# Gated cross-attention and a ternary feed-forward block with residual paths

A Trainium2 kernel in raw Bass, and a series of changes to it. Each change is traced through the code, then its result is given.

The kernel splits projected queries, keys and weights into high and low float32r parts, runs attention over 16 head pairs, and then a quantised feed-forward part. In the attention phase, `c_pe` fills PSUM banks 4 and 5 with score tops, banks 0 to 3 with scores, and banks 6 and 7 with value products, over a lead of 22 tops and 134 macros. `c_dve` reduces banks 4 and 5 to negated row maxima in `nmv`, folds them into `nmt`, and later normalises each block. Banks 4 and 5 are also lent to `rows`, `sums` and `project`, so each has a release semaphore, `dve_free4` or `dve_free5`, and a table, `use4` or `use5`, that counts its earlier uses. The scalar engine computes the exponentials into a ring of `NP` = 6 slots, GpSimd adds them up, and the sync engine issues the loads and stores, all ordered by explicit semaphore waits.

## The inputs

The reference program's inputs, by name, type and shape:

~~~text
x: float32 [4, 1024, 512]
ctx_2048: float32 [4, 1024, 1024]
mask_BxS2_fk1: float32 [4, 1024]
g_xattn: float32 [1]
g_ffn: float32 [1]
L0_xattn_W_src: float32 [1024, 1024]
L0_xattn_b_src: float32 [1024]
L0_xattn_W_tgt: float32 [512, 512]
L0_xattn_b_tgt: float32 [512]
L0_xattn_W_out: float32 [512, 1024]
L0_xattn_b_out: float32 [512]
L0_ffn_w1: float32 [2048, 512]
L0_ffn_conv_w: float32 [2048, 1, 3]
L0_ffn_conv_b: float32 [2048]
L0_ffn_w2: float32 [512, 2048]
~~~

## The kernel

This version passes the check below. Parts that the changes do not touch are left out, as marked.

~~~python
from contextlib import ExitStack
import concourse.bass as bass
from concourse import mybir
F32 = mybir.dt.float32
F32R = mybir.dt.float32r
BF16 = mybir.dt.bfloat16
ALU = mybir.AluOpType
ACT = mybir.ActivationFunctionType
AX = mybir.AxisListType
P = 128
B, S, D, SRC = 4, 1024, 512, 1024
H, HD = 8, 64
HID = 2048
NT = S // P
KD, KS, KH = D // P, SRC // P, HID // P
CH = 512
NCH = B * S // CH
CT = CH // P
PAIRS = H // 2
MAGIC = 12582912.0
MASKED = -(2.0 ** 120)
LN_EPS = 1e-5
ds = bass.ds
NP = 6
def flamingo_gated_block(nc, x, ctxT, mask, mask_cols, g_x, g_f, wsT, bk_cols, b_v, wtT, bq_cols, woT, b_out,
                         w1T, conv_w, conv_b, w2T, ident_d, sum_d, ones_d, out):
    kd = nc.dram_tensor("k_split", (B * PAIRS, 2, P, S), F32).ap()
    qd = nc.dram_tensor("q_split", (B * PAIRS, 2, P, S), F32).ap()
    vd = nc.dram_tensor("v_full", (B * S, D), F32).ap()
    md = nc.dram_tensor("row_max", (B * PAIRS, 16, 2, P), F32).ap()
    base_d = nc.dram_tensor("base", (B * S, D), F32).ap()
    x2_d = nc.dram_tensor("x2", (B * S, D), F32).ap()
    w1q_d = nc.dram_tensor("w1_ternary", (D, HID), BF16).ap()
    w2q_d = nc.dram_tensor("w2_ternary", (HID, D), BF16).ap()
    with ExitStack() as ctx:
        used = {"at": 16512}
        def sb(name, shape, dt):
            size = 2 if dt == BF16 else 4
            for n in shape[1:]:
                size *= n
            t = nc.alloc_sbuf_tensor_at(name, shape, dt, offset=used["at"])
            used["at"] += (size + 31) // 32 * 32
            return t
        def sem(name):
            return ctx.enter_context(nc.semaphore(name))
        ps = ctx.enter_context(nc.psum_tensor("ps", [P, 8, 512], F32))
# ... lines 47 to 64 left out
        PERSIST = used["at"]
        wsh = sb("wsh", [P, KS, 2 * D], F32R)
        wsl = sb("wsl", [P, KS, 2 * D], F32R)
        WSTAGE = used["at"]
# ... lines 69 to 74 left out
        TOP_AB = used["at"]
# ... lines 76 to 87 left out
        TOP_A = used["at"]
        CRAW = (229344 - 4 * KS * CH) // 32 * 32
# ... lines 90 to 94 left out
        CHL = used["at"]
        chl = sb("chl", [P, 2, KS, CH], F32R)
        CHUNK_END = used["at"]
# ... lines 98 to 107 left out
        TOP_W = used["at"]
        SLOT = 4 * KS * CH
        VV = CHL + 4 * KD * CH
# ... lines 111 to 125 left out
        zr = sb("zr", [P, 16], F32)
        assert used["at"] <= CHL + SLOT
        used["at"] = CHL + SLOT
        bx = sb("bx", [P, NT, D], F32)
        XN = used["at"]
        qk_slots = []
        for i in (2, 0, 1):
            qk_slots.append((i, sb(f"qh{i}", [P, S], F32R), sb(f"kh{i}", [P, S], F32R)))
        qk_slots.sort(key=lambda t: t[0])
        qh, kh = [t[1] for t in qk_slots], [t[2] for t in qk_slots]
        zt = sb("zt", [P, CH], F32)
        rb = sb("rb", [P, CH], F32)
        junk = sb("junk", [P, 2, CH], BF16)
        nmt = sb("nmt", [P, P], F32)
        assert used["at"] <= 229344
        D_SMALL = XN + 4 * NT * D + 8 * S
        used["at"] = TOP_W
        hT = sb("hT", [P, NT, HID], F32)
        xi = sb("xi", [P, NT, D], BF16)
        DIAG = used["at"]
        diag = sb("diag", [P, NT, P], F32)
        assert used["at"] <= TOP_AB + SLOT
        used["at"] = DIAG - 2 * NT * D
        h_third = sb("h_third", [P, S], F32)
        last_tap = [sb("last_tap0", [P, S], F32), sb("last_tap1", [P, S], F32)]
# ... lines 151 to 217 left out
        sp_mcol = sem("sp_mcol")
        sp_max_out = sem("sp_max_out")
        sp_maug = [sem(f"sp_maug{i}") for i in range(2)]
        sp_bx = sem("sp_bx")
        sp_x2_out = sem("sp_x2_out")
        sp_ffw = sem("sp_ffw")
        pool_zero = sem("pool_zero")
        pool_acc = sem("pool_acc")
        dve_mbias = sem("dve_mbias")
        dve_free4 = sem("dve_free4")
        dve_free5 = sem("dve_free5")
        dve_nm = sem("dve_nm")
        dve_inv = sem("dve_inv")
        dve_un = sem("dve_un")
        dve_ul = sem("dve_ul")
        act_p = sem("act_p")
        act_uh = sem("act_uh")
        pe_mx = sem("pe_mx")
        pe_mt = sem("pe_mt")
        pe_st = sem("pe_st")
        pe_pv = sem("pe_pv")
        pe_z = sem("pe_z")
        pe_y = sem("pe_y")
        sp_xn_in = sem("sp_xn_in")
        sp_x2_in = sem("sp_x2_in")
        sp_out = sem("sp_out")
        sp_tick = sem("sp_tick")
        dve_tick = sem("dve_tick")
# ... lines 246 to 257 left out
        AF_DVE = {name: i + 1 for i, name in enumerate([f"stat{j}" for j in range(CT)] + [f"aggr{j}" for j in range(CT)] + ["rstd"]
                                                       + [f"ln{j}" for j in range(CT)])}
        AF_DVE_N = len(AF_DVE)
        A_DVE = {}
# ... lines 262 to 267 left out
        A_DVE_N = n
        A_ACT = {name: i + 1 for i, name in enumerate([f"th{k}" for k in range(KD)] + [f"qh{m}" for m in range(PAIRS)])}
        A_ACT_N = len(A_ACT)
        B_DVE = {}
# ... lines 272 to 277 left out
        B_DVE_N = n
        B_ACT = {name: i + 1 for i, name in enumerate([f"kh{m}" for m in range(PAIRS)]
                                                      + [f"vh{j}" for j in range(CT)])}
        B_ACT_N = len(B_ACT)
        NG, UNITS, LEAD = B * PAIRS, 16 * B * PAIRS, 22
        LAST = 2 * NG - 1
        ZBLK = {4 * blk + 6: blk for blk in range(LAST)} | {4 * LAST + 5: LAST}
        TURNS = {8 * g - 3: g for g in range(1, NG)}
        YS = {32 * (b + 1) + i: [(b, i)] for b in range(B - 1) for i in range(NT)}
        for i, s in enumerate((128, 128, 129, 129, 132, 132, 133, 133)):
            YS.setdefault(s, []).append((B - 1, i))
        MACROS = 134
# ... lines 290 to 297 left out
                if n < UNITS:
                    use4["a", n], use5["b", n] = len(use4), len(use5)
            if s - 1 in ZBLK:
                inv["r", ZBLK[s - 1]] = len(inv) + 1
                inv["t", ZBLK[s - 1]] = len(inv) + 1
            if s in TURNS:
                use4["t", TURNS[s]] = len(use4)
                inv["row", TURNS[s]] = len(inv) + 1
            if s in ZBLK:
                use4["z", ZBLK[s]] = len(use4)
            for b, i in YS.get(s, ()):
                use5["y", b, i] = len(use5)
        def heads(n):
            of_both = (0, dve_free4, use4["a", n]), (1, dve_free5, use5["b", n])
            return of_both[::-1] if (n - LEAD) // 2 in YS else of_both
        def added(u):
            return 7 * (u // NT) + max(1, u % NT)
        def counts(names):
            return {name: i + 1 for i, name in enumerate(names)}, len(names)
        LN_DVE, LN_DVE_N = counts([f"stat{i}" for i in range(NT)] + [f"aggr{i}" for i in range(NT)] + ["rstd"]
                                  + [f"ln{i}" for i in range(NT)] + [f"am{i}" for i in range(NT)]
                                  + ["amc", "rec", "asc", "adq", "diag"]
                                  + [f"{w}{i}" for i in range(NT) for w in ("xr", "xi")])
        LN_ACT, LN_ACT_N = counts(["std", "row"] + [f"xT{i}" for i in range(NT // 2)])
        D_DVE, D_DVE_N = counts(["g0", "g1"]
                                + [f"{w}{j + 2 * (w == 'g') - 2 * (w == 'hmax')}" for j in range(KH) for w in ("g", "c0", "hmax")
                                   if not (w == "g" and j + 2 >= KH) and not (w == "hmax" and j < 2)]
# ... lines 325 to 327 left out
        D_ACT, D_ACT_N = counts(["c1_0", "c2_0", "c1_1", "c2_1"]
# ... lines 329 to 346 left out
        N_SPLIT = len(splits)
        N_FAST = 4
        POOL_B, POOL_ALL = 2 * KS, 2 * (N_SPLIT - N_FAST)
        def stage(i, like):
            t = wstage[:, i % 2, :]
            return t.rearrange("p (k o) -> p k o", k=2) if len(like.shape) == 3 else t
        @block.sync
        def _(sp):
            def load_x(c, slot):
                sp.dma_start(xa[:, slot], x[ds(c * CH, CH), :].rearrange("(j p) d -> p j d", p=P)).then_inc(sp_xa[slot], 16)
            def load_split(i):
                if 2 <= i < N_FAST + 2:
                    sp.wait_ge(dve_wl, i - 1)
                elif i >= 2:
                    sp.wait_ge(pool_split, 2 * (i - 1 - N_FAST))
                sp.dma_start(stage(i, splits[i][0]), splits[i][0]).then_inc(sp_wstage[i % 2], 16)
# ... lines 363 to 379 left out
            def a_stores(b, half):
                c = b * 2 + half
                for m in range(PAIRS):
                    sl = m % 2
                    sp.wait_ge(act_a, c * A_ACT_N + A_ACT[f"qh{m}"])
                    sp.wait_ge(dve_a, c * A_DVE_N + A_DVE[f"ql{m}"])
                    for w, t in ((0, kqh), (1, kql)):
                        sp.dma_start(qd[b * PAIRS + m, w, :, half * CH:(half + 1) * CH], t[:, sl, :].bitcast(F32)).then_inc(sp_q_out[sl], 16)
                sp.wait_ge(dve_a, c * A_DVE_N + A_DVE[f"base{CT - 1}"])
            def a_loads(b, half):
                c = b * 2 + half
                if half == 0:
                    sp.dma_start(maskb[:], mask[ds(b, 1), 0:CH].broadcast_to([P, CH])).then_inc(sp_maska, 16)
                else:
                    sp.dma_start(maskb[:], mask[ds(b, 1), CH:S].broadcast_to([P, CH])).then_inc(sp_maska, 16)
                for i, src in enumerate((w1_flat, w2_flat)):
                    sp.dma_start(wraw[:, i, :], src[ds(c * P, P), :]).then_inc(sp_wraw, 16)
# ... lines 397 to 411 left out
            def load_craw(b, half):
                sp.dma_start(craw[:], ctxT[ds(b, 1), :, half * CH:(half + 1) * CH].rearrange("a (k p) s -> p (a k) s", p=P)).then_inc(sp_craw, 16)
            def load_maskb(b, half):
                sp.dma_start(maskb[:], mask[ds(b, 1), half * CH:(half + 1) * CH].broadcast_to([P, CH])).then_inc(sp_maskk, 16)
            def load_wraw(c):
                for i, src in enumerate((w1_flat, w2_flat)):
                    sp.dma_start(wraw[:, i, :], src[ds(c * P, P), :]).then_inc(sp_wraw2, 16)
            def load_qk(g):
                sp.dma_start(qh[g % 3][:].bitcast(F32), qd[g, 0]).then_inc(sp_qk[g % 3], 16)
                sp.dma_start(kh[g % 3][:].bitcast(F32), kd[g, 0]).then_inc(sp_qk[g % 3], 16)
            def load_lo(g):
                sp.dma_start(ql[:, g % 2, :].bitcast(F32), qd[g, 1]).then_inc(sp_lo[g % 2], 16)
                sp.dma_start(kl[:, g % 2, :].bitcast(F32), kd[g, 1]).then_inc(sp_lo[g % 2], 16)
            def load_vv(g):
                b, m = g // PAIRS, g % PAIRS
                sp.dma_start(vv[:, g % 2], vd[b * S:(b + 1) * S, m * P:(m + 1) * P].rearrange("(j p) d -> p j d", p=P)).then_inc(sp_vv[g % 2], 16)
            def load_mrow(b):
                sp.dma_start(mbias[:, b % 2, :], mask[b:b + 1, :].broadcast_to([P, S])).then_inc(sp_mrow[b % 2], 16)
            def max_rows(g):
                sp.wait_ge(dve_free4, use4["t", g] + 1)
                sp.dma_start(md[g], mt[:].bitcast(F32)).then_inc(sp_max_out, 16)
                sp.wait_ge(sp_max_out, 16 * (g + 1))
                for e in range(2):
                    sp.dma_start(maug[64 * e:64 * e + 2, g % 2, :].bitcast(F32).rearrange("w (i t) -> w i t", t=P),
                                 md[g, 8 * e:8 * e + 8].rearrange("i w t -> w i t")).then_inc(sp_maug[g % 2], 16)
            def b_chunk(b, half, last):
                c = b * 2 + half
                if not last:
                    sp.wait_ge(dve_cl, c * KS + 2 * KS)
                    sp.sem_inc(sp_tick, 1)
                    load_craw(b + 1, half)
                for m in range(PAIRS):
# ... lines 444 to 490 left out
            sp.wait_ge(pe_bv, NCH * CT + 8)
            sp.wait_ge(dve_b, NCH * B_DVE_N)
            load_mrow(0)
            sp.dma_start(mcol[:], mask_cols).then_inc(sp_mcol, 16)
            load_lo(0)
            load_vv(0)
            sp.dma_start(bx[:], base_d[0:S, :].rearrange("(j p) d -> p j d", p=P)).then_inc(sp_bx, 16)
            sp.dma_start(w1q[:], w1q_d.rearrange("(k p) o -> p k o", p=P)).then_inc(sp_ffw, 16)
            sp.dma_start(w2q[:], w2q_d.rearrange("(k p) o -> p k o", p=P)).then_inc(sp_ffw, 16)
            sp.wait_ge(pool_zero, 4)
            max_rows(0)
            def store_x2(b):
                sp.wait_ge(dve_free5, use5["y", b, NT - 1] + 1)
                sp.dma_start(x2_d[b * S:(b + 1) * S, :].rearrange("(j p) d -> p j d", p=P), bx[:]).then_inc(sp_x2_out, 16)
            def load_xn(b):
                sp.dma_start(xn[:], x2_d[ds(b * S, S), :].rearrange("(j p) d -> p j d", p=P)).then_inc(sp_xn_in, 16)
            for g in range(NG):
                b = g // PAIRS
                if g:
                    sp.wait_ge(pe_st, 16 * g)
                if g + 2 < NG:
                    load_qk(g + 2)
                if g + 1 < NG:
                    load_lo(g + 1)
                    if g:
                        sp.wait_ge(pe_pv, 16 * g)
                    load_vv(g + 1)
                if g % PAIRS == 0 and b + 1 < B:
                    if b:
                        sp.wait_ge(dve_free5, use5["b", 64 * b - 1] + 1)
                        sp.wait_ge(dve_free4, use4["a", 64 * b - 1] + 1)
                    load_mrow(b + 1)
                if g % PAIRS == 1 and b:
# ... lines 524 to 532 left out
            def store_load(b):
                sp.wait_ge(sp_out, 16 * b + 16)
                sp.sem_inc(sp_tick, 1)
                sp.dma_start(x2[:], x2_d[ds(b * S, S), :].rearrange("(j p) d -> p j d", p=P)).then_inc(sp_x2_in, 16)
            def store(b):
                sp.wait_ge(dve_d, b * D_DVE_N + D_DVE_N)
                sp.sem_inc(sp_tick, 1)
                sp.dma_start(out[ds(b * S, S), :].rearrange("(j p) d -> p j d", p=P), x2[:]).then_inc(sp_out, 16)
# ... lines 541 to 551 left out
        def _(pool):
            for i in range(N_FAST, N_SPLIT):
# ... lines 554 to 556 left out
                pool.wait_ge(pool_split, 2 * (i - N_FAST) + 1)
                nc.gpsimd.tensor_tensor(lo, stage(i, hi), hi.bitcast(F32), ALU.subtract).then_inc(pool_split, 1)
            pool.wait_ge(dve_b, NCH * B_DVE_N)
            pool.wait_ge(pe_bv, NCH * CT + 8)
# ... lines 561 to 571 left out
            for blk in range(2 * NG):
                for j in range(1, NT):
# ... lines 574 to 578 left out
                    else:
                        pool.wait_ge(pool_acc, 7 * blk + j - 1)
                        first = acc[:, blk % 2, :]
                    nc.gpsimd.tensor_tensor(acc[:, blk % 2, :], first, pr[:, (8 * blk + j) % NP, :], ALU.add).then_inc(pool_acc, 1)
            with pool.Fori(0, B) as b:
                for j in range(KH):
                    pool.wait_ge(act_d, b * D_ACT_N + D_ACT[f"c2_{j}"])
                    nc.gpsimd.tensor_tensor(h[j % 3], h[j % 3], last_tap[j % 2][:], ALU.add).then_inc(pool_tap, 1)
        def c_act(act):
            def exp(u):
                blk, j = u // NT, u % NT
                act.wait_ge(pe_st, u + 1)
                if u >= NP:
                    act.wait_ge(pe_pv, u - NP + 1)
                    act.wait_ge(pool_acc, added(u - NP))
                act.activation(pr[:, u % NP, :], ps[:, 2 * (u % 2):2 * (u % 2) + 2, :].rearrange("p a t -> p (a t)"), ACT.Exp,
                               bias=mcol[:, (u // 64) * NT + j:(u // 64) * NT + j + 1], scale=1.0 / HD ** 0.5).then_inc(act_p, 1)
            def upper(blk):
                b, m, t = blk // 8, blk % 8 // 2, blk % 2
                act.wait_ge(dve_un, blk + 1)
                if b:
                    act.wait_ge(pe_y, 8 * (b - 1) + 4 * t + 4)
                act.activation(uh[:, m, t * CH:(t + 1) * CH], un[:, blk % 2, :], ACT.Copy).then_inc(act_uh, 1)
# ... lines 602 to 609 left out
        def _(act):
            def std(c):
                act.wait_ge(dve_af, c * AF_DVE_N + AF_DVE[f"aggr{CT - 1}"])
                act.activation(rstd[:, 0, :], mv[:, :, 1], ACT.Sqrt, bias=eps).then_inc(act_std, 1)
# ... lines 614 to 630 left out
            def weight_hi(i):
                act.wait_ge(sp_wstage[i % 2], 16 * (i // 2 + 1))
                act.activation(splits[i][1], stage(i, splits[i][1]), ACT.Copy).then_inc(act_wh, 1)
# ... lines 634 to 645 left out
            def split_hi(c, slot):
                act.wait_ge(sp_craw, c * 16 + 16)
                act.wait_ge(pe_bv, c * CT + 4)
                for k in range(KS):
                    act.activation(chh[:, slot, k, :], craw[:, k, :], ACT.Copy).then_inc(act_ch, 1)
# ... lines 651 to 676 left out
            def ln_std(b):
                act.wait_ge(dve_ln, b * LN_DVE_N + LN_DVE[f"aggr{NT - 1}"])
                act.activation(rs2[:, 0, :], mv2[:, :, 1], ACT.Sqrt, bias=eps).then_inc(act_ln, 1)
            def ln_row(b):
                act.wait_ge(pe_row, b + 1)
                act.activation(row[:], ps[:, 2:4, :].rearrange("p a t -> p (a t)"), ACT.Copy).then_inc(act_ln, 1)
            def ln_turned(b, u):
                act.wait_ge(pe_xt, b * (NT // 2) + u + 1)
                act.activation(xiT[:, :, u * 2 * P:(u + 1) * 2 * P].rearrange("p k (j t) -> p j k t", j=2),
                               ps[:, 2 + u % 2, :].bitcast(BF16).rearrange("p (j k t) -> p j k t", k=KD, j=2), ACT.Copy).then_inc(act_ln, 1)
            def ffn(b, nxt):
                dn, an = b * D_DVE_N, b * D_ACT_N
                def taps(j):
                    act.wait_ge(dve_d, dn + D_DVE[f"g{j}"])
                    if j >= 3:
                        act.wait_ge(pe_ct, b * KH + j - 2)
                    act.activation(h[j % 3], gp[:, j % 3, 1:S + 1], ACT.Identity, bias=convb[:, j:j + 1],
                                   scale=convw[:, j, 1:2]).then_inc(act_d, 1)
                    if j >= 2:
                        act.wait_ge(pool_tap, b * KH + j - 1)
                    act.activation(last_tap[j % 2][:], gp[:, j % 3, 2:S + 2], ACT.Copy, scale=convw[:, j, 2:3]).then_inc(act_d, 1)
                def integers(i):
                    if i == 0:
# ... lines 700 to 746 left out
        def ln_stat(dve, b, i):
            if i == 0:
                dve.wait_ge(sp_xn_in, b * 16 + 16)
            dve.bn_stats(st2[:, i, :], xn[:, i, :]).then_inc(dve_ln, 1)
        def ln_steps(dve, b):
            n0 = b * LN_DVE_N
            def done(name):
                dve.wait_ge(dve_ln, n0 + LN_DVE[name])
            def stats(i0):
                for i in range(i0, i0 + 4):
                    ln_stat(dve, b, i)
            def aggregate():
                for i in range(NT):
                    done(f"stat{i}")
                    dve.sem_inc(dve_tick, 1)
                    dve.bn_aggr(mv2[:, i, :], st2[:, i, :]).then_inc(dve_ln, 1)
            def normal():
                dve.wait_ge(act_ln, b * LN_ACT_N + LN_ACT["std"])
                dve.reciprocal(rs2[:, 1, :], rs2[:, 0, :]).then_inc(dve_ln, 1)
                done("rstd")
                for i in range(NT):
                    dve.tensor_scalar(xn[:, i, :], xn[:, i, :], mv2[:, i, 0:1], rs2[:, 1, i:i + 1], ALU.subtract, ALU.mult).then_inc(dve_ln, 1)
            def maxes(i0):
                for i in range(i0, i0 + 4):
                    done(f"ln{i}")
                    dve.tensor_reduce(amax[:, i:i + 1], xn[:, i, :], AX.X, ALU.max, apply_absolute_value=True).then_inc(dve_ln, 1)
            def scales():
# ... lines 774 to 777 left out
                done("rec")
                dve.tensor_scalar(asc[:], asc[:], 127.0, None, ALU.mult).then_inc(dve_ln, 1)
                dve.tensor_scalar(adq[:], amax[:], deq1, None, ALU.mult).then_inc(dve_ln, 1)
                done("adq")
                dve.tensor_tensor(diag[:], ident[:].unsqueeze(1).broadcast_to([P, NT, P]),
                                  adq[:].unsqueeze(2).broadcast_to([P, NT, P]), ALU.mult).then_inc(dve_ln, 1)
            def integers(i0):
                for i in range(i0, i0 + 4):
                    dve.tensor_scalar(xn[:, i, :], xn[:, i, :], asc[:, i:i + 1], MAGIC, ALU.mult, ALU.add).then_inc(dve_ln, 1)
                    done(f"xr{i}")
                    dve.tensor_scalar(xi[:, i, :], xn[:, i, :], MAGIC, None, ALU.subtract).then_inc(dve_ln, 1)
            return [lambda: stats(0), lambda: stats(4), aggregate, normal, lambda: maxes(0),
                    lambda: (maxes(4), scales()), lambda: integers(0), lambda: integers(4)]
        def c_dve(dve):
            def tops(n):
                g, i, kk = n // 16, n % 16 // 2, n % 2
                b = g // PAIRS
                if n % 64 == 0 and b:
                    bias(b)
                if n % 16 == 0 and g:
                    dve.wait_ge(dve_nm, g)
                for e, free, use in heads(n):
                    dve.wait_ge(pe_mx, n + 1)
                    c = (8 * e + i) * 2 + kk
                    dve.tensor_tensor_reduce(out=junk[:, e, :], in0=ps[:, 4 + e, :], in1=mbias[:, b % 2, kk * CH:(kk + 1) * CH], scale=-1.0,
                                             scalar=3.0e38, op0=ALU.add, op1=ALU.min, accum_out=nmv[:, c:c + 1]).then_inc(free, 1)
                if n % 16 == 15:
                    dve.wait_ge(dve_free4, use4["a", n] + 1)
                    dve.wait_ge(dve_free5, use5["b", n] + 1)
                    if g:
                        dve.wait_ge(pe_mt, g)
                    dve.tensor_reduce(nmt[:, 0:16], nmv[:].rearrange("p (c k) -> p c k", k=2), AX.X, ALU.min).then_inc(dve_nm, 1)
            def bias(b):
                dve.wait_ge(sp_mrow[b % 2], 16 * (b // 2 + 1))
                dve.tensor_scalar(mbias[:, b % 2, :], mbias[:, b % 2, :], 0.0, MASKED, ALU.is_equal, ALU.mult).then_inc(dve_mbias, 1)
                dve.wait_ge(dve_mbias, b + 1 + (b > 0))
            def rows(g):
                dve.wait_ge(pe_mt, g + 1)
                if g:
                    dve.wait_ge(sp_max_out, 16 * g)
                dve.tensor_copy(mt[:, 0, :], ps[0:16, 4, 0:P]).then_inc(dve_inv, 1)
                dve.wait_ge(dve_inv, inv["row", g])
                dve.tensor_tensor(mt[:, 1, :], ps[0:16, 4, 0:P], mt[:, 0, :].bitcast(F32), ALU.subtract).then_inc(dve_free4, 1)
            def sums(blk):
                dve.wait_ge(pe_z, blk + 1)
                dve.transpose(zt[:], ps[:, 4, :]).then_inc(dve_free4, 1)
            def inverse(blk):
                dve.wait_ge(dve_free4, use4["z", blk] + 1)
                dve.reciprocal(zr[:], zt[:].rearrange("p (a r) -> p a r", r=32)[:, :, 0]).then_inc(dve_inv, 1)
                dve.wait_ge(dve_inv, inv["r", blk])
                dve.transpose(rb[:].rearrange("p (a r) -> p a r", r=32), zr[:].unsqueeze(2).broadcast_to([P, 16, 32])).then_inc(dve_inv, 1)
            def normal(blk):
                dve.wait_ge(dve_inv, inv["t", blk])
                dve.wait_ge(pe_pv, 8 * blk + 8)
                if blk >= 2:
                    dve.wait_ge(dve_ul, blk - 1)
                dve.tensor_tensor(un[:, blk % 2, :], ps[:, 6 + blk % 2, :], rb[:], ALU.mult).then_inc(dve_un, 1)
            def lower(blk):
                m, t = blk % 8 // 2, blk % 2
                dve.wait_ge(act_uh, blk + 1)
                dve.tensor_tensor(ul[:, m, t * CH:(t + 1) * CH], un[:, blk % 2, :], uh[:, m, t * CH:(t + 1) * CH].bitcast(F32),
                                  ALU.subtract).then_inc(dve_ul, 1)
            def finish(b, i):
                if i == 0:
                    dve.wait_ge(sp_bx, 16 * (b + 1))
                dve.wait_ge(pe_y, b * NT + i + 1)
                dve.scalar_tensor_tensor(out=bx[:, i, :], in0=ps[:, 5, :], scalar=gate_x, in1=bx[:, i, :],
                                         op0=ALU.mult, op1=ALU.add).then_inc(dve_free5, 1)
            bias(0)
            dve.wait_ge(sp_mcol, 16)
            dve.tensor_scalar(mcol[:], mcol[:], 0.0, MASKED, ALU.is_equal, ALU.mult).then_inc(dve_mbias, 1)
            dve.wait_ge(pool_zero, 4)
            for n in range(16):
                tops(n)
            rows(0)
            for n in range(16, LEAD):
                tops(n)
            for s in range(MACROS):
                for a in range(2):
                    n = 2 * s + LEAD + a
# ... lines 858 to 873 left out
        def _(dve):
            dve.memset(eps, LN_EPS).then_inc(dve_const, 1)
            def norm(b, slot):
# ... lines 877 to 890 left out
                for j in range(CT):
                    dve.tensor_scalar(lna[:, j, :], xa[:, slot, j, :], mv[:, j, 0:1], rstd[:, 1, j:j + 1],
                                      ALU.subtract, ALU.mult).then_inc(dve_af, 1)
            def weight_lo(i):
                dve.wait_ge(act_wh, i + 1)
                dve.tensor_tensor(splits[i][2], stage(i, splits[i][1]), splits[i][1].bitcast(F32), ALU.subtract).then_inc(dve_wl, 1)
            def a_chunk(b, slot, first, last):
                c = b * 2 + slot
                dn, an = c * A_DVE_N, c * A_ACT_N
                for k in range(KD):
                    dve.wait_ge(act_a, an + A_ACT[f"th{k}"])
                    dve.tensor_tensor(ltl[:, k, :], ps[:, k, :], lth[:, k, :].bitcast(F32), ALU.subtract).then_inc(dve_a, 1)
                if first:
                    for i in range(N_FAST // 2, N_FAST):
                        weight_lo(i)
                    dve.wait_ge(act_const, 1)
                    dve.wait_ge(sp_const, 128)
                    dve.tensor_scalar(bo[:], bo[:], gate_x, None, ALU.mult).then_inc(dve_const, 1)
                    dve.wait_ge(dve_const, 2)
                for j in range(CT):
                    dve.tensor_tensor(xa[:, slot, j, :], xa[:, slot, j, :], bo[:], ALU.add).then_inc(dve_a, 1)
                if not last:
                    norm(b + slot, 1 - slot)
# ... lines 914 to 918 left out
                for m in range(PAIRS):
# ... lines 920 to 922 left out
                    dve.scalar_tensor_tensor(out=kq[:, m % 2, :], in0=ps[:, 4 + m, :], scalar=bq[:, m:m + 1], in1=maskb[:],
                                             op0=ALU.add, op1=ALU.mult).then_inc(dve_a, 1)
                    dve.wait_ge(act_a, an + A_ACT[f"qh{m}"])
                    dve.wait_ge(dve_a, dn + A_DVE[f"q{m}"])
                    dve.tensor_tensor(kql[:, m % 2, :], kq[:, m % 2, :], kqh[:, m % 2, :].bitcast(F32), ALU.subtract).then_inc(dve_a, 1)
                if not last:
                    dve.wait_ge(pe_at, c * KD + 2 * KD)
                for j in range(CT):
                    dve.wait_ge(pe_ab, c * CT + CT + j + 1)
                    dve.wait_ge(dve_a, dn + A_DVE[f"xb{j}"])
                    dve.scalar_tensor_tensor(out=lna[:, j, :], in0=ps[:, 4 + j, :], scalar=gate_x, in1=xa[:, slot, j, :],
                                             op0=ALU.mult, op1=ALU.add).then_inc(dve_a, 1)
            dve.sem_inc(sp_base_out, 16)
            norm(0, 0)
# ... lines 937 to 946 left out
            def split_lo(c, slot):
                for k in range(KS):
                    dve.wait_ge(act_ch, c * KS + k + 1)
                    dve.tensor_tensor(chl[:, slot, k, :], craw[:, k, :], chh[:, slot, k, :].bitcast(F32), ALU.subtract).then_inc(dve_cl, 1)
            def b_chunk(b, half, last):
                c = b * 2 + half
# ... lines 953 to 956 left out
                for m in range(PAIRS):
# ... lines 958 to 960 left out
                    dve.scalar_tensor_tensor(out=kq[:, m % 2, :], in0=ps[:, m, :], scalar=bk[:, m:m + 1], in1=maskb[:],
                                             op0=ALU.add, op1=ALU.mult).then_inc(dve_b, 1)
                    dve.wait_ge(act_b, an + B_ACT[f"kh{m}"])
                    dve.wait_ge(dve_b, dn + B_DVE[f"k{m}"])
                    dve.tensor_tensor(kql[:, m % 2, :], kq[:, m % 2, :], kqh[:, m % 2, :].bitcast(F32), ALU.subtract).then_inc(dve_b, 1)
                for j in range(CT):
                    dve.wait_ge(pe_bv, c * CT + 8 + j + 1)
                    if j:
                        dve.wait_ge(act_b, an + B_ACT[f"vh{j - 1}"])
                    dve.tensor_tensor(vf[:], ps[:, 4 + j, :], bv[:], ALU.add).then_inc(dve_b, 1)
                    if j % 2 == 0:
                        ternary(c, j // 2)
            def ternary(c, i):
                if i == 0:
                    dve.wait_ge(sp_wraw2, c * 32 + 32)
                    dve.wait_ge(sp_wq_out, c * 32 + 16)
                dve.tensor_scalar(wraw[:, i, :], wraw[:, i, :], wscale[:, i:i + 1], MAGIC, ALU.mult, ALU.add).then_inc(dve_b, 1)
                dve.wait_ge(dve_b, c * B_DVE_N + B_DVE[f"wr{i}"])
                dve.tensor_scalar(wraw[:, i, :], wraw[:, i, :], MAGIC + 1.0, MAGIC - 1.0, ALU.min, ALU.max).then_inc(dve_b, 1)
                dve.wait_ge(dve_b, c * B_DVE_N + B_DVE[f"wc{i}"])
                dve.tensor_scalar(wtb[:, i, :], wraw[:, i, :], MAGIC, None, ALU.subtract).then_inc(dve_b, 1)
            dve.wait_ge(dve_a, NCH * A_DVE_N)
            split_lo(0, 0)
            N = 1.0 / (D * HID)
            dve.tensor_reduce(wmean, wabs[:], AX.X, ALU.add).then_inc(dve_const, 1)
            dve.wait_ge(pe_wsum, 1)
            dve.tensor_scalar(wmean, ps[:, 7, 0:2], N, 1e-5, ALU.mult, ALU.max).then_inc(dve_const, 1)
            dve.wait_ge(dve_const, 4)
            dve.reciprocal(wscale, wmean).then_inc(dve_const, 1)
            dve.tensor_scalar(deq1, wmean[:, 0:1], 1.0 / 127.0, None, ALU.mult).then_inc(dve_const, 1)
            dve.tensor_scalar(deq2, wmean[:, 1:2], gate_f, 1.0 / 127.0, ALU.mult, ALU.mult).then_inc(dve_const, 1)
            dve.wait_ge(dve_const, 7)
            dve.wait_ge(sp_bconst, 32)
# ... lines 994 to 999 left out
            def ffn(b, nxt):
                dn, an = b * D_DVE_N, b * D_ACT_N
                def done(name):
                    dve.wait_ge(dve_d, dn + D_DVE[name])
                def scaled(j):
                    dve.wait_ge(pe_h, b * KH + j + 1)
                    if j >= 3:
                        done(f"c0{j - 3}")
                    dve.tensor_tensor(gp[:, j % 3, 1:S + 1], ps[:, 2 * (j % 2):2 * (j % 2) + 2, :].rearrange("p a t -> p (a t)"),
                                      row[:], ALU.mult).then_inc(dve_d, 1)
                def biggest(j):
                    dve.wait_ge(act_d, an + D_ACT[f"silu{j}"])
                    dve.tensor_reduce(hmax[:, j, :], hT[:, :, j * P:(j + 1) * P], AX.X, ALU.max, apply_absolute_value=True).then_inc(dve_d, 1)
                def round_up(i):
                    if i == 0:
                        for cols in (slice(0, HID // 2), slice(HID // 2, HID)):
                            dve.tensor_scalar(hT[:, 0, cols], hT[:, 0, cols], hsc[:, 0:1], MAGIC, ALU.mult, ALU.add).then_inc(dve_d, 1)
                        return
                    dve.tensor_scalar(hT[:, i, :], hT[:, i, :], hsc[:, i:i + 1], MAGIC, ALU.mult, ALU.add).then_inc(dve_d, 1)
                dve.wait_ge(act_ln, b * LN_ACT_N + LN_ACT["row"])
                scaled(0)
                scaled(1)
                for j in range(KH):
# ... lines 1023 to 1025 left out
                    dve.scalar_tensor_tensor(out=h[j % 3], in0=gp[:, j % 3, 0:S], scalar=convw[:, j, 0:1], in1=h[j % 3],
                                             op0=ALU.mult, op1=ALU.add).then_inc(dve_d, 1)
                    if j >= 2:
                        biggest(j - 2)
# ... lines 1030 to 1037 left out
                done("hrec")
                dve.tensor_scalar(hsc[:], hsc[:], 127.0, None, ALU.mult).then_inc(dve_d, 1)
                dve.tensor_scalar(hdq[:], hm[:], deq2, None, ALU.mult).then_inc(dve_d, 1)
                done("hdq")
                for i in range(3):
# ... lines 1043 to 1047 left out
                for i in range(NT):
# ... lines 1049 to 1053 left out
                    dve.scalar_tensor_tensor(out=x2[:, i, :], in0=ps[:, i % 2, :], scalar=hdq[:, i:i + 1], in1=x2[:, i, :],
                                             op0=ALU.mult, op1=ALU.add).then_inc(dve_d, 1)
            for step in ln_steps(dve, 0):
                step()
# ... lines 1058 to 1063 left out
        def split_mm(pe, acc, lhs, rhs, n):
            for k in range(n):
                (lh, ll), (rh, rl) = lhs(k), rhs(k)
                pe.matmul(acc, lh, rh, start=k == 0, stop=False)
                pe.matmul(acc, lh, rl, start=False, stop=False)
                last = pe.matmul(acc, ll, rh, start=False, stop=k == n - 1)
            return last
        def ln_row(pe, b):
            pe.wait_ge(dve_ln, b * LN_DVE_N + LN_DVE["diag"])
            for t in range(2):
                last = pe.matmul(ps[:, 2 + t, :], ones[:], diag[:, 4 * t:4 * t + 4, :], start=True, stop=True)
            last.then_inc(pe_row, 1)
        def c_pe(pe):
            def tops(n):
                g, i, kk = n // 16, n % 16 // 2, n % 2
                if n % 16 == 0:
                    pe.wait_ge(sp_qk[g % 3], 32 * (g // 3 + 1))
                for e, free, use in heads(n):
                    if use:
                        pe.wait_ge(free, use)
                    last = pe.matmul(ps[:, 4 + e, :], qh[g % 3][64 * e:64 * e + 64, i * P:(i + 1) * P],
                                     kh[g % 3][64 * e:64 * e + 64, kk * CH:(kk + 1) * CH], start=True, stop=True)
                last.then_inc(pe_mx, 1)
            def score(u):
                g, t, j = u // 16, u % 16 // 8, u % 8
                if u % 16 == 0:
                    pe.wait_ge(sp_lo[g % 2], 32 * (g // 2 + 1))
                    pe.wait_ge(sp_maug[g % 2], 32 * (g // 2 + 1))
                if u >= 2:
                    pe.wait_ge(act_p, u - 1)
                keys, tokens = slice(j * P, (j + 1) * P), slice(t * CH, (t + 1) * CH)
                terms = ((kh[g % 3][:, keys], qh[g % 3][:, tokens]), (kl[:, g % 2, keys], qh[g % 3][:, tokens]),
                         (kh[g % 3][:, keys], ql[:, g % 2, tokens]), (aug1[:], maug[:, g % 2, tokens]))
                for w, (of_keys, of_tokens) in enumerate(terms):
                    for e in range(2):
                        last = pe.matmul(ps[:, 2 * (u % 2) + e, :], of_keys[64 * e:64 * e + 64, :], of_tokens[64 * e:64 * e + 64, :],
                                         start=w == 0, stop=w == 3)
                last.then_inc(pe_st, 1)
            def product(u):
                g, blk, j = u // 16, u // 8, u % 8
                if u % 16 == 0:
                    pe.wait_ge(sp_vv[g % 2], 16 * (g // 2 + 1))
                if j == 0 and blk >= 2:
                    pe.wait_ge(dve_un, blk - 1)
                pe.wait_ge(act_p, u + 1)
                for e in range(2):
                    last = pe.matmul(ps[64 * e:64 * e + 64, 6 + blk % 2, :], vv[:, g % 2, j, 64 * e:64 * e + 64],
                                     pr[:, u % NP, e * CH:(e + 1) * CH], start=j == 0, stop=j == NT - 1)
                last.then_inc(pe_pv, 1)
            def rows(g):
                pe.wait_ge(dve_nm, g + 1)
                pe.wait_ge(dve_free4, use4["t", g])
                pe.transpose(ps[:, 4, 0:P], nmt[:], ident[:]).then_inc(pe_mt, 1)
            def sums(blk):
                pe.wait_ge(pool_acc, 7 * (blk + 1))
                pe.wait_ge(dve_free4, use4["z", blk])
                for e in range(2):
                    last = pe.matmul(ps[64 * e:64 * e + 64, 4, :], ones[:, 0:HD], acc[:, blk % 2, e * CH:(e + 1) * CH], start=True, stop=True)
                last.then_inc(pe_z, 1)
            def project(b, i):
                pe.wait_ge(dve_ul, 8 * b + 7 + i // 4)
                pe.wait_ge(dve_free5, use5["y", b, i])
                split_mm(pe, ps[:, 5, :], lambda k: (uh[:, k, i * P:(i + 1) * P], ul[:, k, i * P:(i + 1) * P]),
                         lambda k: (wo2h[:, k, :], wo2l[:, k, :]), KD).then_inc(pe_y, 1)
            pe.wait_ge(pool_split, POOL_ALL)
            pe.wait_ge(dve_b, NCH * B_DVE_N)
            pe.wait_ge(pool_zero, 4)
            for n in range(16):
                tops(n)
            rows(0)
            for n in range(16, LEAD):
                tops(n)
            for s in range(MACROS):
                for a in range(2):
                    if 2 * s + a < UNITS:
                        score(2 * s + a)
                    if a == 0 and 2 * s + LEAD < UNITS:
                        tops(2 * s + LEAD)
                for a in range(2):
                    if 0 <= 2 * s - 2 + a < UNITS:
                        product(2 * s - 2 + a)
                    if a == 0 and 2 * s + LEAD + 1 < UNITS:
                        tops(2 * s + LEAD + 1)
                if s in TURNS:
                    rows(TURNS[s])
                if s in ZBLK:
                    sums(ZBLK[s])
                for b, i in YS.get(s, ()):
                    project(b, i)
        @block.tensor
        def _(pe):
            def turn(c):
                pe.wait_ge(dve_af, c * AF_DVE_N + AF_DVE_N)
                for k in range(KD):
                    for j in range(CT):
                        last = pe.transpose(ps[:, k, j * P:(j + 1) * P], lna[:, j, k * P:(k + 1) * P], ident[:])
                    last.then_inc(pe_at, 1)
# ... lines 1161 to 1197 left out
                    def rhs(k):
                        if first and m == 0:
                            pe.wait_ge(dve_cl, k + 1)
                        return chh[:, half, k, :], chl[:, half, k, :]
# ... lines 1202 to 1230 left out
            def ffn(b, nxt):
                dn, an = b * D_DVE_N, b * D_ACT_N
                def first(j):
                    if j >= 2:
                        pe.wait_ge(dve_d, dn + D_DVE[f"g{j - 2}"])
                    for t in range(2):
                        for k in range(KD):
                            last = pe.matmul(ps[:, 2 * (j % 2) + t, :], w1q[:, k, j * P:(j + 1) * P], xiT[:, k, t * 512:(t + 1) * 512],
                                             start=k == 0, stop=k == KD - 1)
                    last.then_inc(pe_h, 1)
# ... lines 1241 to 1267 left out
                for i in range(NT):
                    if i + 1 < NT and i:
                        turn_h(i + 1)
                    pe.wait_ge(act_d, an + D_ACT[f"hT{i}" if i else "hTa0"])
                    if i >= 2:
                        pe.wait_ge(dve_d, dn + D_DVE[f"o{i - 2}"])
# ... lines 1274 to 1292 left out
_INS = ["x", "ctxT", "mask", "mask_cols", "g_x", "g_f", "wsT", "bk_cols", "b_v", "wtT", "bq_cols", "woT", "b_out",
        "w1T", "conv_w", "conv_b", "w2T", "ident", "sumid", "ones"]
def kernel(**inputs):
# ... lines 1296 to 1300 left out
    def cols(v):
        return v.reshape(-1, P).T
# ... lines 1303 to 1326 left out
    for name in _INS:
        v = np.ascontiguousarray(arrays[name])
        feed[f"in_{name}"] = v
        args.append(nc.dram_tensor(f"in_{name}", v.shape, mybir.dt.from_np(v.dtype), kind="ExternalInput").ap())
    out = nc.dram_tensor("out_0", (B * S, D), F32, kind="ExternalOutput").ap()
# ... lines 1332 to 1335 left out
~~~

## The check

Each version is built for the chip and then run in the instruction-level simulator with its race detector on. The run must end, and the outputs must be finite and agree with the reference within bounds. A version can fail by a data race (a PSUM bank conflict among them), a semaphore race, a deadlock, NaN or inf, wrong values, a read of memory that it has not written, or a refusal by the build. The simulator fills memory that was never written with NaN and refuses most reads of bytes that still belong to an earlier tile.

## Change 1, to the kernel above

~~~diff
--- before.py
+++ after.py
@@ -794,9 +794,7 @@
                 b = g // PAIRS
                 if n % 64 == 0 and b:
                     bias(b)
-                if n % 16 == 0 and g:
-                    dve.wait_ge(dve_nm, g)
-                for e, free, use in heads(n):
+                for e, free, use in ((0, dve_free4, use4["a", n]), (1, dve_free5, use5["b", n])):
                     dve.wait_ge(pe_mx, n + 1)
                     c = (8 * e + i) * 2 + kk
                     dve.tensor_tensor_reduce(out=junk[:, e, :], in0=ps[:, 4 + e, :], in1=mbias[:, b % 2, kk * CH:(kk + 1) * CH], scale=-1.0,
~~~

In `c_dve`, `tops` drops its wait on `dve_nm` at the start of each later group and reads banks 4 and 5 in a fixed order, while `c_pe` keeps `heads(n)`. Two things are to be checked: whether every write of `nmv` for a new group is ordered after the `tensor_reduce` that reads it into `nmt`, and whether `pe_mx` covers both banks before `c_dve` reads either.

`nmv` has 32 columns, and `c = (8 * e + i) * 2 + kk` makes each group of 16 values of `n` rewrite all of them. Group 1 ends at `n` = 31, where the `tensor_reduce` reads the columns and raises `dve_nm` to 2. At `n` = 32 column 0 is written behind `dve.wait_ge(pe_mx, n + 1)`, a count of 33. In `c_pe`, `tops(32)` waits on `dve_free4` and `dve_free5`, whose last counted increments belong to the two reductions of `n` = 31. `rows(1)` does wait for `dve_nm` at 2, but it stands behind `tops(33)`, which itself needs bank 4 released at `n` = 32. No wait places the write after the read, and the Trainium skill's "VectorE: DVE Perf Modes" says that the flush between Vector instructions is not a data-visibility fence.

`pe_mx` rises on `last`, the second matmul of each `n`, and matmuls complete in program order. Both banks are full before either read. The unordered rewrite of `nmv` is a data race.

Verdict: it fails with a data race.

Result: the version failed with a data race.

~~~text
RaceCondition: Single-core race (core 0)
WRITE(nmv_102) without proper synchronization with prior op READ(nmv_102) which is DVE instruction #633, but this WRITE is only synchronized with DVE instructions through #632.
Prior Instruction I-5091 : DVE TensorReduce wait:S[pe_mt]>=1 out=[dt.float32@nmt_116_set:[[128, 128], [1, 16]]] in=[dt.float32@nmv_102_set:[[32, 128], [2, 16], [1, 2]]] op=AluOpType.min axis=AxisListType.X  update:S[dve_nm]++1
[cut]
~~~

## Change 2, to the kernel above

~~~diff
--- before.py
+++ after.py
@@ -135,7 +135,7 @@
         qh, kh = [t[1] for t in qk_slots], [t[2] for t in qk_slots]
         zt = sb("zt", [P, CH], F32)
         rb = sb("rb", [P, CH], F32)
-        junk = sb("junk", [P, 2, CH], BF16)
+        junk = sb("junk", [P, CH], F32)
         nmt = sb("nmt", [P, P], F32)
         assert used["at"] <= 229344
         D_SMALL = XN + 4 * NT * D + 8 * S
@@ -227,9 +227,11 @@
         dve_free4 = sem("dve_free4")
         dve_free5 = sem("dve_free5")
         dve_nm = sem("dve_nm")
+        dve_mt = sem("dve_mt")
         dve_inv = sem("dve_inv")
         dve_un = sem("dve_un")
         dve_ul = sem("dve_ul")
+        dve_x2 = sem("dve_x2")
         act_p = sem("act_p")
         act_uh = sem("act_uh")
         pe_mx = sem("pe_mx")
@@ -307,9 +309,6 @@
                 use4["z", ZBLK[s]] = len(use4)
             for b, i in YS.get(s, ()):
                 use5["y", b, i] = len(use5)
-        def heads(n):
-            of_both = (0, dve_free4, use4["a", n]), (1, dve_free5, use5["b", n])
-            return of_both[::-1] if (n - LEAD) // 2 in YS else of_both
         def added(u):
             return 7 * (u // NT) + max(1, u % NT)
         def counts(names):
@@ -428,7 +427,7 @@
             def load_mrow(b):
                 sp.dma_start(mbias[:, b % 2, :], mask[b:b + 1, :].broadcast_to([P, S])).then_inc(sp_mrow[b % 2], 16)
             def max_rows(g):
-                sp.wait_ge(dve_free4, use4["t", g] + 1)
+                sp.wait_ge(dve_mt, g + 1)
                 sp.dma_start(md[g], mt[:].bitcast(F32)).then_inc(sp_max_out, 16)
                 sp.wait_ge(sp_max_out, 16 * (g + 1))
                 for e in range(2):
@@ -500,7 +499,7 @@
             sp.wait_ge(pool_zero, 4)
             max_rows(0)
             def store_x2(b):
-                sp.wait_ge(dve_free5, use5["y", b, NT - 1] + 1)
+                sp.wait_ge(dve_x2, (b + 1) * NT)
                 sp.dma_start(x2_d[b * S:(b + 1) * S, :].rearrange("(j p) d -> p j d", p=P), bx[:]).then_inc(sp_x2_out, 16)
             def load_xn(b):
                 sp.dma_start(xn[:], x2_d[ds(b * S, S), :].rearrange("(j p) d -> p j d", p=P)).then_inc(sp_xn_in, 16)
@@ -794,12 +793,10 @@
                 b = g // PAIRS
                 if n % 64 == 0 and b:
                     bias(b)
-                if n % 16 == 0 and g:
-                    dve.wait_ge(dve_nm, g)
-                for e, free, use in heads(n):
+                for e, free, use in ((0, dve_free4, use4["a", n]), (1, dve_free5, use5["b", n])):
                     dve.wait_ge(pe_mx, n + 1)
                     c = (8 * e + i) * 2 + kk
-                    dve.tensor_tensor_reduce(out=junk[:, e, :], in0=ps[:, 4 + e, :], in1=mbias[:, b % 2, kk * CH:(kk + 1) * CH], scale=-1.0,
+                    dve.tensor_tensor_reduce(out=junk[:], in0=ps[:, 4 + e, :], in1=mbias[:, b % 2, kk * CH:(kk + 1) * CH], scale=-1.0,
                                              scalar=3.0e38, op0=ALU.add, op1=ALU.min, accum_out=nmv[:, c:c + 1]).then_inc(free, 1)
                 if n % 16 == 15:
                     dve.wait_ge(dve_free4, use4["a", n] + 1)
@@ -817,7 +814,8 @@
                     dve.wait_ge(sp_max_out, 16 * g)
                 dve.tensor_copy(mt[:, 0, :], ps[0:16, 4, 0:P]).then_inc(dve_inv, 1)
                 dve.wait_ge(dve_inv, inv["row", g])
-                dve.tensor_tensor(mt[:, 1, :], ps[0:16, 4, 0:P], mt[:, 0, :].bitcast(F32), ALU.subtract).then_inc(dve_free4, 1)
+                dve.tensor_tensor(mt[:, 1, :], ps[0:16, 4, 0:P], mt[:, 0, :].bitcast(F32), ALU.subtract).then_inc(dve_mt, 1)
+                dve.sem_inc(dve_free4, 1)
             def sums(blk):
                 dve.wait_ge(pe_z, blk + 1)
                 dve.transpose(zt[:], ps[:, 4, :]).then_inc(dve_free4, 1)
@@ -842,7 +840,8 @@
                     dve.wait_ge(sp_bx, 16 * (b + 1))
                 dve.wait_ge(pe_y, b * NT + i + 1)
                 dve.scalar_tensor_tensor(out=bx[:, i, :], in0=ps[:, 5, :], scalar=gate_x, in1=bx[:, i, :],
-                                         op0=ALU.mult, op1=ALU.add).then_inc(dve_free5, 1)
+                                         op0=ALU.mult, op1=ALU.add).then_inc(dve_x2, 1)
+                dve.sem_inc(dve_free5, 1)
             bias(0)
             dve.wait_ge(sp_mcol, 16)
             dve.tensor_scalar(mcol[:], mcol[:], 0.0, MASKED, ALU.is_equal, ALU.mult).then_inc(dve_mbias, 1)
@@ -1078,7 +1077,7 @@
                 g, i, kk = n // 16, n % 16 // 2, n % 2
                 if n % 16 == 0:
                     pe.wait_ge(sp_qk[g % 3], 32 * (g // 3 + 1))
-                for e, free, use in heads(n):
+                for e, free, use in ((0, dve_free4, use4["a", n]), (1, dve_free5, use5["b", n])):
                     if use:
                         pe.wait_ge(free, use)
                     last = pe.matmul(ps[:, 4 + e, :], qh[g % 3][64 * e:64 * e + 64, i * P:(i + 1) * P],
@@ -1135,15 +1134,14 @@
                 tops(n)
             for s in range(MACROS):
                 for a in range(2):
-                    if 2 * s + a < UNITS:
-                        score(2 * s + a)
-                    if a == 0 and 2 * s + LEAD < UNITS:
-                        tops(2 * s + LEAD)
-                for a in range(2):
-                    if 0 <= 2 * s - 2 + a < UNITS:
-                        product(2 * s - 2 + a)
-                    if a == 0 and 2 * s + LEAD + 1 < UNITS:
-                        tops(2 * s + LEAD + 1)
+                    u, n = 2 * s + a, 2 * s + LEAD + a
+                    if u < UNITS:
+                        score(u)
+                    if n < UNITS:
+                        tops(n)
+                for u in (2 * s - 2, 2 * s - 1):
+                    if 0 <= u < UNITS:
+                        product(u)
                 if s in TURNS:
                     rows(TURNS[s])
                 if s in ZBLK:
~~~

The change makes `junk` one shared F32 row, drops `heads` and the `dve_nm` wait, regroups the tensor-engine loop, and adds `dve_mt` and `dve_x2` beside separate `sem_inc` calls. Two things are to be checked: whether `dve_free4` and `dve_free5` rise only after `rows` and `finish` have read their `ps` banks, and whether `nmv` is rewritten only after its `tensor_reduce` has read it.

In `rows` the subtraction that reads `ps[0:16, 4, 0:P]` now raises `dve_mt`, and `dve.sem_inc(dve_free4, 1)` follows as its own instruction. "PSUM — Partial Sum Buffer" of the Trainium skill says that semaphore ops run on the sequencer, which waits for earlier instructions to be dispatched, not completed. Bank 4 can be released to `tops(16)` during that read; `finish` has the same fault with `dve_free5`.

For `nmv`, `n` = 32 rewrites column 0 with no wait on `dve_nm`, while the `tensor_reduce` of `n` = 31 reads it: a further fault.

Both come after `n` = 0. There the two heads write all 512 columns of `junk[:]` behind the same `dve.wait_ge(pe_mx, n + 1)`, a count of 1. `tops(0)` in `c_pe` raises that count before either reduction starts, so it says nothing about the first one's completion. The two writes race. The minima leave through `accum_out` to columns 0 and 16, which this overwrite does not touch; the pair still breaks the check's race rule.

Verdict: it fails with a data race.

Result: the version failed with a data race.

~~~text
RaceCondition: Single-core race (core 0)
WRITE(junk_115) without proper synchronization with prior op WRITE(junk_115) which is DVE instruction #502, but this WRITE is only synchronized with DVE instructions through #500.
Prior Instruction I-4954 : DVE TENSOR_TENSOR_REDUCE_ADD_MIN wait:S[pe_mx]>=1 out=[dt.float32@junk_115_set:[[512, 128], [1, 512]], dt.float32@nmv_102_set:[[32, 128], [1, 1]]] in=[dt.float32@ps_set+2048:[[4096, 128], [1, 512]], dt.float32@mbias_99_set:[[2048, 128], [1, 512]], 300000000000000000000000000000000000000, -1] isa_opcode=174 verify=True op_name=TENSOR_TENSOR_REDUCE_ADD_MIN rd1_en=True subdim=0 shape=CustomDveShape.TTSS imm2=0.0 row=1 perf_max=0 stateful=False 
[cut]
~~~

## Change 3, to the kernel above

~~~diff
--- before.py
+++ after.py
@@ -796,7 +796,7 @@
                     bias(b)
                 if n % 16 == 0 and g:
                     dve.wait_ge(dve_nm, g)
-                for e, free, use in heads(n):
+                for e, free, use in ((0, dve_free4, use4["a", n]), (1, dve_free5, use5["b", n])):
                     dve.wait_ge(pe_mx, n + 1)
                     c = (8 * e + i) * 2 + kk
                     dve.tensor_tensor_reduce(out=junk[:, e, :], in0=ps[:, 4 + e, :], in1=mbias[:, b % 2, kk * CH:(kk + 1) * CH], scale=-1.0,
@@ -1078,7 +1078,7 @@
                 g, i, kk = n // 16, n % 16 // 2, n % 2
                 if n % 16 == 0:
                     pe.wait_ge(sp_qk[g % 3], 32 * (g // 3 + 1))
-                for e, free, use in heads(n):
+                for e, free, use in ((0, dve_free4, use4["a", n]), (1, dve_free5, use5["b", n])):
                     if use:
                         pe.wait_ge(free, use)
                     last = pe.matmul(ps[:, 4 + e, :], qh[g % 3][64 * e:64 * e + 64, i * P:(i + 1) * P],
@@ -1135,15 +1135,14 @@
                 tops(n)
             for s in range(MACROS):
                 for a in range(2):
-                    if 2 * s + a < UNITS:
-                        score(2 * s + a)
-                    if a == 0 and 2 * s + LEAD < UNITS:
-                        tops(2 * s + LEAD)
-                for a in range(2):
-                    if 0 <= 2 * s - 2 + a < UNITS:
-                        product(2 * s - 2 + a)
-                    if a == 0 and 2 * s + LEAD + 1 < UNITS:
-                        tops(2 * s + LEAD + 1)
+                    u, n = 2 * s + a, 2 * s + LEAD + a
+                    if u < UNITS:
+                        score(u)
+                    if n < UNITS:
+                        tops(n)
+                for u in (2 * s - 2, 2 * s - 1):
+                    if 0 <= u < UNITS:
+                        product(u)
                 if s in TURNS:
                     rows(TURNS[s])
                 if s in ZBLK:
~~~

Both `tops` functions now take banks 4 and 5 in a fixed order, and the tensor engine issues both `score` and `tops` pairs of a macro before its two `product` calls. Two things are to be checked: whether no `tops` wait on `dve_free4` or `dve_free5` depends on a `product` now issued later, and whether the `use4` and `use5` counts still match the order of bank uses.

Macro `s` now issues `score(2s)`, `tops(2s+22)`, `score(2s+1)`, `tops(2s+23)`, then `product(2s-2)` and `product(2s-1)`. The one call that moved ahead of a product is `tops(2s+23)`. Its `n` is odd, so it skips `sp_qk` and waits for the reductions of `n` = 2s+22. On the vector engine `normal(blk)` waits for `product(8*blk+7)`, issued in macro 4*blk+4, and it first waits for `inverse(blk)`, which follows `sums(blk)` of macro 4*blk+6 (129 for the last block). On the scalar engine `exp(2s+4)` is the first to need `product(2s-2)`, and its score belongs to macro s+2. No circle closes.

`score` writes banks 0 to 3 and `product` banks 6 and 7, so banks 4 and 5 keep the order tops, `rows`, `sums`, `project` in which `use4` and `use5` are filled. Each bank has its own table, so visiting 4 before 5 alters no number. `use5["y", 0, 0]` is one above `use5["b", 87]`, and `tops(88)` waits for one more, the read in `finish(0, 0)`. Every overwrite stays behind its reader.

Verdict: it passes the check.

Result: the version passed the check.

## Change 4, to the kernel above

~~~diff
--- before.py
+++ after.py
@@ -307,9 +307,6 @@
                 use4["z", ZBLK[s]] = len(use4)
             for b, i in YS.get(s, ()):
                 use5["y", b, i] = len(use5)
-        def heads(n):
-            of_both = (0, dve_free4, use4["a", n]), (1, dve_free5, use5["b", n])
-            return of_both[::-1] if (n - LEAD) // 2 in YS else of_both
         def added(u):
             return 7 * (u // NT) + max(1, u % NT)
         def counts(names):
@@ -796,7 +793,7 @@
                     bias(b)
                 if n % 16 == 0 and g:
                     dve.wait_ge(dve_nm, g)
-                for e, free, use in heads(n):
+                for e, free, use in ((0, dve_free4, use4["a", n]), (1, dve_free5, use5["b", n])):
                     dve.wait_ge(pe_mx, n + 1)
                     c = (8 * e + i) * 2 + kk
                     dve.tensor_tensor_reduce(out=junk[:, e, :], in0=ps[:, 4 + e, :], in1=mbias[:, b % 2, kk * CH:(kk + 1) * CH], scale=-1.0,
@@ -1078,7 +1075,7 @@
                 g, i, kk = n // 16, n % 16 // 2, n % 2
                 if n % 16 == 0:
                     pe.wait_ge(sp_qk[g % 3], 32 * (g // 3 + 1))
-                for e, free, use in heads(n):
+                for e, free, use in ((0, dve_free4, use4["a", n]), (1, dve_free5, use5["b", n])):
                     if use:
                         pe.wait_ge(free, use)
                     last = pe.matmul(ps[:, 4 + e, :], qh[g % 3][64 * e:64 * e + 64, i * P:(i + 1) * P],
~~~

The change deletes `heads` and makes `tops` in `c_dve` and `c_pe` visit bank 4 and then bank 5 for every `n`. Two things are to be checked: whether each `use4` and `use5` count still names the previous release of its bank, and whether the fixed order around the `project` and `finish` calls of `YS` leaves no circular wait on `dve_free5`.

`use4` and `use5` are separate tables, and `use4["a", n], use5["b", n] = len(use4), len(use5)` fills both for one `n`, so the order of visiting the banks enters neither number. The reversal used to apply in macros 32 to 39, 64 to 71 and 96 to 103, that is `n` = 86 to 101, 150 to 165 and 214 to 229. After macro 32, `use5["y", 0, 0]` is one above `use5["b", 87]`, and `use5["b", 88]` one above that, so `tops(88)` still waits for the read in `finish(0, 0)`. The increment of `pe_mx` follows both bank waits, so each `junk[:, e, :]` is rewritten after the reduction before it.

In `c_pe`, `project(0, 0)` closes macro 32 and stands ahead of `tops(88)`. It waits for `dve_ul` at 7, raised by `lower(6)`, whose `sums(6)` ran in macro 30. `finish(0, 0)` then needs `pe_y` at 1 and the `bx` load. Neither needs a matmul of `n` = 88, so taking bank 4 first delays no release of bank 5, and the waits form no circle.

Verdict: it passes the check.

Result: the version passed the check.

## Change 5, on top of change 3

~~~diff
--- before.py
+++ after.py
@@ -796,7 +796,7 @@
                     bias(b)
                 if n % 16 == 0 and g:
                     dve.wait_ge(dve_nm, g)
-                for e, free, use in ((0, dve_free4, use4["a", n]), (1, dve_free5, use5["b", n])):
+                for e, free, use in heads(n):
                     dve.wait_ge(pe_mx, n + 1)
                     c = (8 * e + i) * 2 + kk
                     dve.tensor_tensor_reduce(out=junk[:, e, :], in0=ps[:, 4 + e, :], in1=mbias[:, b % 2, kk * CH:(kk + 1) * CH], scale=-1.0,
@@ -1078,7 +1078,7 @@
                 g, i, kk = n // 16, n % 16 // 2, n % 2
                 if n % 16 == 0:
                     pe.wait_ge(sp_qk[g % 3], 32 * (g // 3 + 1))
-                for e, free, use in ((0, dve_free4, use4["a", n]), (1, dve_free5, use5["b", n])):
+                for e, free, use in heads(n):
                     if use:
                         pe.wait_ge(free, use)
                     last = pe.matmul(ps[:, 4 + e, :], qh[g % 3][64 * e:64 * e + 64, i * P:(i + 1) * P],
~~~

Both `tops` functions go back to the order given by `heads(n)`, while the tensor engine keeps issuing both `score` and `tops` pairs before the two `product` calls. Two things are to be checked: whether the `dve_free4` and `dve_free5` waits hold with bank 5 first in the macros of `YS`, and whether no `tops` wait depends on a `product` that the tensor engine issues after it.

`heads` reverses the banks for `n` = 86 to 101, 150 to 165 and 214 to 229. `tops(88)` then waits first on `dve_free5`, for `use5["b", 88]`, one above `use5["y", 0, 0]`; that count includes the increment by which `finish(0, 0)` ends its read of bank 5. The bank 4 matmul follows behind `dve_free4` and carries `pe_mx`. Matmuls complete in program order, so `pe_mx` at 89 covers both banks, and `c_dve` awaits it before each read. `n` = 95 still awaits both release counts before the `tensor_reduce`, and `n` = 96 awaits `dve_nm` at 6.

In macro `s` the call ahead of `product(2s-2)` is `tops(2s+23)`, which waits for the two reductions of `n` = 2s+22. `normal(blk)` on the vector engine needs `product(8*blk+7)` of macro 4*blk+4, and it runs behind `inverse(blk)`, hence behind `sums(blk)` of macro 4*blk+6 or 129. `exp(u)` needs `product(u-6)`, so `product(2s-2)` is first needed by `exp(2s+4)`, whose score comes two macros later. Each awaited product is already ahead in the tensor engine's queue.

Verdict: it passes the check.

Result: the version passed the check.
